# A change to a kernel

A Trainium2 kernel in raw Bass. Each change is traced through the code before it is run; then its result is given, and at the end why.

## The inputs

From the reference program:

~~~python
kernel_name = 'mk_gnn_preln_d4_gnn_r32_1f10a5'
~~~

The reference program's inputs, by name, type and shape:

~~~text
x: float32 [3125, 32]
src: int32 [53125]
dst: int32 [53125]
edge_attr_16: float32 [53125, 16]
edge_type_20: int32 [53125]
L0_gnn_V1: float32 [8, 32, 32]
L0_gnn_a1: float32 [20, 8]
L0_gnn_loop1: float32 [32, 32]
L0_gnn_b1: float32 [32]
L0_gnn_V2: float32 [8, 32, 32]
L0_gnn_a2: float32 [20, 8]
L0_gnn_loop2: float32 [32, 32]
L0_gnn_b2: float32 [32]
L2_gnn_W1f: float32 [80, 64]
L2_gnn_b1f: float32 [64]
L2_gnn_W2f: float32 [64, 32]
L2_gnn_b2f: float32 [32]
L2_gnn_W1b: float32 [80, 64]
L2_gnn_b1b: float32 [64]
L2_gnn_W2b: float32 [64, 32]
L2_gnn_b2b: float32 [32]
L2_gnn_W1n: float32 [64, 64]
L2_gnn_b1n: float32 [64]
L2_gnn_W2n: float32 [64, 32]
L2_gnn_b2n: float32 [32]
L3_gnn_Wq: float32 [32, 32]
L3_gnn_Wk: float32 [32, 32]
L3_gnn_Wv: float32 [32, 32]
L3_gnn_Wo: float32 [32, 32]
~~~

## The kernel

This version passes the check below. Parts that the changes do not touch are left out, as marked.

~~~python
from contextlib import ExitStack
import concourse.bass as bass
from concourse import mybir
ALU = mybir.AluOpType
ACT = mybir.ActivationFunctionType
F32 = mybir.dt.float32
BF16 = mybir.dt.bfloat16
F16 = mybir.dt.float16
I32 = mybir.dt.int32
U32 = mybir.dt.uint32
AX_X = mybir.AxisListType.X
P = 128
N = 3125
E = 53125
R = 20
NBASIS = 8
F = 32
FE = 16
HID = 64
HEADS, DH = 4, 8
LN_EPS = 1e-5
# ... lines 22 to 37 stand in the diff
BANK = 512
class Steps:
    def __init__(self, eng, sem, base=0):
        self.eng, self.sem, self.base, self.count = eng, sem, base, 0
    def done(self, instruction):
        instruction.then_inc(self.sem, 1)
        self.count += 1
        self.eng.wait_ge(self.sem, self.base + self.count)
# ... lines 46 to 65 left out
def build(nc, a, out):
    ctx = ExitStack()
    def sb(stack, name, shape, dt=F32):
        return stack.enter_context(nc.sbuf_tensor(name, shape, dt))
# ... lines 70 to 72 left out
    def sem(stack, name):
        taken.append(stack.enter_context(nc.semaphore(name)))
        return taken[-1]
    def clear_semaphores():
        with nc.Block() as block:
            @block.gpsimd
            def _(pool):
                numbers = sorted(x.num for x in taken)
# ... lines 81 to 83 left out
                        pool.sem_clear(range(first, n + 1))
                        first = following
# ... lines 86 to 92 stand in the diff
            "src_rows": nc.dram_tensor("source_rows", (T, P), F16, kind="Internal").ap(),
            "kv": nc.dram_tensor("kv_table", (NP_, 2 * F), F32, kind="Internal").ap(),
# ... lines 95 to 98 left out
            "iota": sb(ctx, "iota", [P, P]),
# ... lines 100 to 108 left out
            "dcol": sb(ctx, "dst_columns", [1, 2, T], I32),
# ... lines 110 to 117 left out
        with ExitStack() as with_records:
# ... lines 119 to 124 left out
            with ExitStack() as st:
                front, parts = flow_front(nc, a, s, sb, sem, st)
                sum_layer(nc, a, s, d, sb, ps, sem, parts)
                flow_layer(nc, a, s, d, sb, ps, sem, front)
# ... lines 129 to 134 left out
def sort_edges(nc, a, s, d, sb, ps, sem):
    with ExitStack() as st:
        stage = sb(st, "stage", [EP, EC, REC])
        dst = sb(st, "dst_in", [EP, EC], I32)
        src = sb(st, "src_in", [EP, EC], I32)
# ... lines 140 to 145 stand in the diff
            rank = sb(st2, "rank", [EP, NB, EC])
            blk = sb(st2, "block_of_dst", [EP, EC])
            tmp = sb(st2, "int_scratch", [EP, EC], I32)
            tmp2 = sb(st2, "int_scratch2", [EP, EC], I32)
            below = sb(st2, "strictly_below", [P, P])
            run = sb(st2, "running_counts", [EP, NB + 1])
            cnt = sb(st2, "block_counts", [EP, NB])
            tot = sb(st2, "total_counts", [EP, NB])
            toti = sb(st2, "total_counts_int", [EP, NB], I32)
            tiles = sb(st2, "block_tiles", [EP, NB])
# ... lines 156 to 161 stand in the diff
            pcol = ps(st2, "p_column", [P, BANK])
            pdb = ps(st2, "p_block_of_tile", [P, BANK])
            loaded = sem(st2, "dst_loaded")
            staged = sem(st2, "edges_loaded")
            consts = sem(st2, "consts")
# ... lines 167 to 169 left out
            tmap = sem(st2, "tile_map_ready")
            recs = sem(st2, "records_zeroed")
# ... lines 172 to 187 stand in the diff
                    pool.memset(s["ident"][:], 0.0).then_inc(consts, 1)
                    pool.memset(s["identb"][:], 0.0).then_inc(consts, 1)
                    pool.memset(s["ones"][:], 1.0).then_inc(consts, 1)
                    pool.memset(below[:], 0.0).then_inc(consts, 1)
                    pool.iota(s["iota"][:], pattern=[[1, P]], base=0, channel_multiplier=0,
                              allow_small_or_imprecise_dtypes=True).then_inc(consts, 1)
                    pool.iota(s["iotab"][:], pattern=[[1, P]], base=0, channel_multiplier=0,
# ... lines 195 to 201 stand in the diff
                    pool.affine_select(out=below[:], in_=below[:], compare_op=ALU.is_ge, fill=1.0, base=0,
                                       pattern=[[-1, P]], channel_multiplier=1).then_inc(consts, 1)
                    pool.memset(s["rec"][:], 0.0).then_inc(recs, 1)
                    pool.wait_ge(recs, 1)
                    pool.memset(s["rec"][:, :, DSTL:DSTL + 1], -1.0).then_inc(recs, 1)
# ... lines 207 to 219 stand in the diff
                        last = dve.tensor_scalar(mask[:, b, :], blk[:], float(b), None, ALU.is_equal)
                    v.done(last)
                    m2 = mask[:].rearrange("p b c -> p (b c)")
                    v.done(dve.tensor_tensor_scan(rank[:].rearrange("p b c -> p (b c)"), m2, m2, 0.0,
                                                  ALU.add, ALU.max))
                    v.done(dve.memset(run[:, 0:1], 0.0))
                    v.done(dve.tensor_copy(run[:, 1:NB + 1], rank[:, :, EC - 1]))
                    dve.tensor_tensor(cnt[:], run[:, 1:NB + 1], run[:, 0:NB], ALU.subtract)\
# ... lines 228 to 233 stand in the diff
                    v.done(dve.tensor_copy(toti[:], tot[:]))
                    v.done(dve.tensor_scalar(toti[:], toti[:], 7, None, ALU.arith_shift_right))
                    v.done(dve.tensor_copy(tiles[:], toti[:]))
                    v.done(dve.tensor_tensor_scan(upto[:], tiles[:], tiles[:], 0.0, ALU.add, ALU.max))
                    v.done(dve.tensor_tensor(off[:], upto[:], tiles[:], ALU.subtract))
                    v.done(dve.scalar_tensor_tensor(out=off[:], in0=off[:], scalar=float(P),
# ... lines 240 to 243 left out
                    for b in range(NB):
                        last = dve.scalar_tensor_tensor(out=rank[:, b, :], in0=rank[:, b, :],
                                                        scalar=off[:, b:b + 1], in1=mask[:, b, :],
                                                        op0=ALU.add, op1=ALU.mult)
                    v.done(last)
                    v.done(dve.tensor_reduce(blk[:], rank[:].rearrange("p b c -> p c b"), AX_X, ALU.add))
                    v.done(dve.tensor_copy(tmp[:], blk[:]))
                    v.done(dve.tensor_scalar(tmp2[:], tmp[:], P - 1, None, ALU.bitwise_and))
# ... lines 252 to 260 stand in the diff
                    dve.tensor_scalar(s["any_tile"][:], tiles[0:1, :], 1.0, None, ALU.min)
                    v.done(dve.tensor_scalar(tot[0:1, :], upto[0:1, :], -1.0, 0.0, ALU.add, ALU.max))
                    dve.tensor_scalar(s["last_tile"][:], tot[0:1, :], float(OW), None, ALU.mult)
                    dve.tensor_scalar(s["dcol"][:, 0, :], dblk, float(F), None, ALU.mult)
# ... lines 265 to 271 stand in the diff
                              skip_group_check=True).then_inc(counts_ready, 1)
                    pe.wait_ge(cols, 1)
                    pe.matmul(pcol[0:NB, 0:1], upto[0:1, :], s["ones"][0:1, 0:1], start=True, stop=True)\
                        .then_inc(cols, 1)
                    pe.wait_ge(tmap, 1)
# ... lines 277 to 335 stand in the diff
                @block.sync
                def _(sp):
                    front["sp"](sp)
    with ExitStack() as st:
        f = sb(st, "index_scratch", [P, T])
        back = sem(st, "records_back")
        vs = sem(st, "index_steps")
        with nc.Block() as block:
# ... lines 344 to 350 stand in the diff
                dve.wait_ge(back, 16)
                v.done(dve.tensor_copy(s["dstl"][:], s["rec"][:, :, DSTL]))
                v.done(dve.tensor_copy(s["idx_src"][:], s["rec"][:, :, SRC]))
                v.done(dve.tensor_scalar(f[:], s["rec"][:, :, SRC], float(R), None, ALU.mult))
                v.done(dve.tensor_tensor(s["idx_msg"][:], f[:], s["rec"][:, :, TYPE], ALU.add))
def norm_vector(dve, s, v, ln_var, ln_std):
# ... lines 357 to 364 left out
    dve.tensor_scalar(stat[:, 1, :], stat[:, 0, :], 1.0 / F, LN_EPS, ALU.mult, ALU.add).then_inc(ln_var, 1)
    dve.wait_ge(ln_std, 1)
    v.done(dve.reciprocal(stat[:, 3, :], stat[:, 2, :]))
    v.done(dve.scalar_tensor_tensor(out=h3, in0=c3, scalar=0.0, in1=bc(3), op0=ALU.max, op1=ALU.mult))
# ... lines 369 to 380 left out
def copy_transposed(eng, copy, s, pt, turned, taken):
    for c in range((NB + 3) // 4):
        n = min(4 * P, NP_ - 4 * P * c)
        eng.wait_ge(turned, c + 1)
        copy(s["hT"][0:F, 4 * P * c:4 * P * c + n], pt[c % 2][0:F, 0:n]).then_inc(taken, 1)
TURNS = (NB + 3) // 4
def relation_weights(a, sb, sem, st, layer):
    V = sb(st, f"basis{layer}", [F, NBASIS, F])
    coef = sb(st, f"coef{layer}", [F, R * NBASIS])
    W = sb(st, f"w_rel{layer}", [F, R, F])
    Wt = sb(st, f"w_rel_term{layer}", [F, R, F])
    w_in, wstep, w_ready = (sem(st, f"{n}{layer}") for n in ("w_in", "wsteps", "w_ready"))
    def load(sp):
        sp.dma_start(V[:], a[f"L0_gnn_V{layer}"].rearrange("b i o -> i b o")).then_inc(w_in, 16)
        sp.dma_start(coef[:], a[f"L0_gnn_a{layer}"].rearrange("(z r) b -> z (r b)", z=1)
                     .to_broadcast([F, R * NBASIS])).then_inc(w_in, 16)
    def make(eng):
# ... lines 398 to 407 left out
        eng.sem_inc(w_ready, 1)
    return W, load, make, w_ready
def table_stage(nc, a, s, d, sb, ps, sem, st, layer, W, w_ready):
# ... lines 411 to 413 left out
    py = [[ps(st, f"p_message{layer}{i}{j}", [P, BANK]) for j in range(2)] for i in range(2)]
# ... lines 415 to 430 left out
    def dve_part(dve, beside=lambda b: None):
# ... lines 432 to 437 left out
        dve.sem_inc(h_ready, 1)
# ... lines 439 to 445 left out
    def act_part(act, beside=lambda b: None):
        if layer == 1:
            norm_scalar(act, s, ln_var, ln_std)
        for b in range(NB):
# ... lines 450 to 452 left out
            act.copy(y[b % 2][:, half:2 * half], py[b % 2][1][:, 0:half]).then_inc(got[1], 1)
# ... lines 454 to 468 left out
RG, RPT, RBUFS = 11, 3, 4
RGT = RG - RPT
RGROUPS = T // RG
# ... lines 472 to 475 left out
def edge_rows(s, d, sb, sem, st, pt):
    srcf = sb(st, "source_centred", [P, T])
    typf = sb(st, "type_float", [P, T])
    turned = [sb(st, f"{n}_turned", [P, CHUNKS, P], F16) for n in ("src", "type")]
    ready, done, copied, out = (sem(st, f"edge_rows_{n}") for n in ("ready", "done", "copied", "out"))
    def dve_part(dve):
        dve.tensor_scalar(srcf[:], s["rec"][:, :, SRC], float(-MIDDLE), None, ALU.add).then_inc(ready, 1)
        dve.tensor_copy(typf[:], s["rec"][:, :, TYPE]).then_inc(ready, 1)
# ... lines 484 to 506 left out
def add_up_pass(nc, a, s, d, sb, ps, sem, k, init, finish):
    name = f"rel{k}"
    with ExitStack() as st:
        acc = ps(st, f"{name}_acc", [P, 2 * BANK])
        parts = init(st, acc)
        with ExitStack() as st1:
            rows = [sb(st1, f"{name}_rows{b}", [P, RGT, F]) for b in range(RBUFS)]
            hot = [sb(st1, f"{name}_onehot{b}", [P, RG, P]) for b in range(RBUFS)]
            srcs = [sb(st1, f"{name}_sources{b}", [P, RW], F16) for b in range(RBUFS)]
            typs = [sb(st1, f"{name}_types{b}", [R, RW], F16) for b in range(RBUFS)]
            which = [sb(st1, f"{name}_source_onehot{b}", [P, NB, RW], BF16) for b in range(2)]
# ... lines 518 to 526 stand in the diff
            pz = ps(st1, f"p_{name}_terms", [P, 2 * BANK])
            pc = ps(st1, f"p_{name}_coef", [P, BANK])
            gathered = s["moved"][name]
            edge_in = [sem(st1, f"{name}_edge_rows_in{b}") for b in range(RBUFS)]
            (rows_used, hot_ready, which_ready, kinds_ready, pick_done, pick_taken, coef_done, coef_taken, z_done, z_taken,
             msg_ready, used, basis_in, parts_ready, steps) = (
                sem(st1, f"{name}_{n}") for n in
# ... lines 534 to 536 left out
            edges = edge_rows(s, d, sb, sem, st1, pz) if k == 1 else None
            with nc.Block() as block:
                @block.gpsimd
                def _(pool):
                    if k == 1:
                        pool.iota(s["node"][:], pattern=[[P, NB]], base=-MIDDLE, channel_multiplier=1,
                                  allow_small_or_imprecise_dtypes=True).then_inc(parts_ready, 1)
                        pool.iota(s["lane"][:], pattern=[[1, 1]], base=0, channel_multiplier=1,
                                  allow_small_or_imprecise_dtypes=True).then_inc(parts_ready, 1)
                    for g in range(RGROUPS):
                        b = g % RBUFS
                        if g >= RBUFS:
                            pool.wait_ge(rows_used, g - RBUFS + 1)
                        for t in range(RGT):
                            pool.indirect_dma_start(
                                out=rows[b][:, t, :], out_offset=None, in_=d["messages"],
                                in_offset=bass.IndirectOffsetOnAxis(
                                    ap=s["idx_msg"][:, g * RG + t:g * RG + t + 1], axis=0)).then_inc(gathered[b], 16)
# ... lines 555 to 561 stand in the diff
                        edges["sp"](sp)
                    parts["sp"](sp)
                    for g in range(RGROUPS):
                        b = g % RBUFS
                        if g >= RBUFS:
                            sp.wait_ge(which_ready, g - RBUFS + 1)
                            sp.wait_ge(kinds_ready, g - RBUFS + 1)
                        at = (g * RG + RGT) * P
                        for n, x, m in (("src_rows", srcs, P), ("type_rows", typs, R)):
                            sp.dma_start(x[b][:], d[n].rearrange("(z t) e -> z (t e)", z=1)[:, at:at + RW]
                                         .to_broadcast([m, RW])).then_inc(edge_in[b], 16)
                @block.vector
                def _(dve):
# ... lines 575 to 578 left out
                    v.done(dve.tensor_tensor(s["sq"][:], s["xc"][:], top(s["xc"][:]), ALU.subtract))
                    for j, n in enumerate(("h", "xc", "sq")):
# ... lines 581 to 586 stand in the diff
                        dve.wait_ge(parts_ready, 3)
                    def onehots(g):
                        b = g % RBUFS
                        if g >= RBUFS:
                            dve.wait_ge(used, g - RBUFS + 1)
                        for t in range(RG):
                            last = dve.tensor_scalar(hot[b][:, t, :], s["iota"][:],
                                                     s["dstl"][:, g * RG + t:g * RG + t + 1], None, ALU.is_equal)
                        last.then_inc(hot_ready, 1)
                    def sources(g):
                        b = g % RBUFS
                        dve.wait_ge(edge_in[b], 32 * (g // RBUFS) + 32)
                        if g >= 2:
                            dve.wait_ge(pick_done, g - 1)
                        for c in range(NB):
                            last = dve.tensor_scalar(which[g % 2][:, c, :], srcs[b][:], s["node"][:, c:c + 1], None,
# ... lines 603 to 608 stand in the diff
                            .then_inc(kinds_ready, 1)
                    def weigh(g):
                        dve.wait_ge(z_done, g + 1)
                        dve.wait_ge(coef_taken, g + 1)
# ... lines 613 to 639 stand in the diff
                        act.wait_ge(pick_done, g + 1)
                        if g >= 2:
                            act.wait_ge(z_done, g - 1)
                        act.copy(gT[g % 2][:], pp[g % 2][0:3 * F, 0:RW]).then_inc(pick_taken, 1)
# ... lines 644 to 646 left out
                        act.copy(coef[g % 2][:].rearrange("p t b -> p (t b)"), pc[:, 0:RPT * NBASIS])\
                            .then_inc(coef_taken, 1)
                @block.tensor
                def _(pe):
# ... lines 651 to 663 stand in the diff
                        for c in range(NB):
                            last = pe.matmul(pp[g % 2][0:3 * F, 0:RW], hs[:, c].rearrange("p k f -> p (k f)"),
                                             which[g % 2][:, c, :], start=(c == 0), stop=(c == NB - 1))
                        last.then_inc(pick_done, 1)
                    def gathered_messages(g):
                        b = g % RBUFS
                        pe.wait_ge(hot_ready, g + 1)
                        pe.wait_ge(gathered[b], 16 * RGT * (g // RBUFS) + 16 * RGT)
# ... lines 672 to 692 left out
                    def picked_messages(g):
                        pe.wait_ge(msg_ready, g + 1)
                        for t in range(RPT):
                            last = add(g, RGT + t, msg[g % 2][:, t, :])
                        last.then_inc(used, 1)
                    for g in range(RGROUPS):
# ... lines 699 to 707 stand in the diff
    for bank in banks:
        pe.matmul(bank, s["ones"][0:1, :], zeros[0:1, :], start=True, stop=True, skip_group_check=True)
def relational_layers(nc, a, s, d, sb, ps, sem):
    def layer(k, after, load=None, **more):
# ... lines 712 to 728 left out
    def after_first(st, acc):
        with ExitStack() as st2:
            front = table_stage(nc, a, s, d, sb, ps, sem, st2, 2, W, w_ready)
# ... lines 732 to 744 left out
        layer(1, after_first, load=load_weights, dve=make_weights)
    layer(2, lambda st, acc: residual_norm(nc, s, d, sb, ps, sem, "a", acc))
def residual_norm(nc, s, d, sb, ps, sem, tag, acc):
    with ExitStack() as st:
        vs, ln_var, ln_std, h_ready, h_out = (sem(st, f"{n}_{tag}") for n in
                                              ("res_steps", "ln_var", "ln_std", "h_ready", "h_out"))
        with nc.Block() as block:
            @block.vector
            def _(dve):
# ... lines 754 to 756 left out
                dve.sem_inc(h_ready, 1)
# ... lines 758 to 766 left out
def sum_layer(nc, a, s, d, sb, ps, sem, more):
# ... lines 768 to 770 left out
    GT = G - PT
    with ExitStack() as st:
# ... lines 773 to 776 left out
        with ExitStack() as st2:
            rows = [sb(st2, f"sum_rows{b}", [P, GT, F]) for b in range(bufs)]
            ibuf = [sb(st2, f"sum_index{b}", [P, GT], U32) for b in range(bufs)]
# ... lines 780 to 788 left out
            indexed, hot_ready, which_ready, used, go, pick_done, pick_taken, src_used = (
                sem(st2, f"sum_{n}") for n in ("indexed", "onehot_ready", "source_onehot_ready", "used", "waits",
                                               "pick_done", "pick_taken", "sources_used"))
            with nc.Block() as block:
                @block.gpsimd
                def _(pool):
                    more["pool"](pool)
                    with pool.Fori(0, rounds) as i:
                        for b in range(bufs):
                            pool.wait_ge(indexed, i * bufs + b + 1)
                            pool.sem_inc(go, 1)
                            for t in range(GT):
                                pool.indirect_dma_start(
                                    out=rows[b][:, t, :], out_offset=None, in_=d["nodes"],
                                    in_offset=bass.IndirectOffsetOnAxis(ap=ibuf[b][:, t:t + 1], axis=0))\
                                    .then_inc(gathered[b], 16)
                @block.sync
                def _(sp):
                    with sp.Fori(0, rounds) as i:
                        for b in range(bufs):
                            sp.wait_ge(src_used, i * bufs + b + 1)
                            sp.dma_start(srcs[b][:], d["src_rows"].rearrange("(z t) e -> z (t e)", z=1)
                                         [:, bass.ds((i * bufs + b) * (G * P) + GT * P, PT * P)]
                                         .to_broadcast([P, PT * P])).then_inc(src_in[b], 16)
                    more["sp"](sp)
                @block.vector
                def _(dve):
                    dve.sem_inc(src_used, bufs)
# ... lines 817 to 820 left out
                    for i in range(rounds):
                        for b in range(bufs):
                            g = i * bufs + b
                            dve.wait_ge(used, g + 1)
                            dve.tensor_copy(ibuf[b][:], s["idx_src"][:, bass.ds(g * G, GT)]).then_inc(indexed, 1)
                            for t in range(G):
                                here = hot[b][:, t, :] if t < GT else hotb[b][:, t - GT, :]
                                iota = s["iota"] if t < GT else s["iotab"]
# ... lines 829 to 838 left out
                            dve.sem_inc(src_used, 1)
                    more["dve"](dve)
                @block.scalar
                def _(act):
                    for i in range(rounds):
                        for b in range(bufs):
                            act.wait_ge(pick_done, i * bufs + b + 1 + 2)
                            act.copy(picked[b % 2][:], pp[b % 2][:, 0:PT * 3 * F]).then_inc(pick_taken, 1)
                @block.tensor
                def _(pe):
                    pe.sem_inc(used, bufs)
                    pe.sem_inc(pick_done, 2)
                    pe.wait_ge(zeroed, 2)
                    clear_acc(pe, s, zeros, [acc[:, 0:BANK], acc[:, BANK:2 * BANK]])
                    regs = [pe.alloc_register(f"sum_col{t}") for t in range(G)]
                    for i in range(rounds):
                        for b in range(bufs):
# ... lines 856 to 866 left out
                            for t in range(GT):
                                col = pe.snap(regs[t], min_val=0, max_val=(NB - 1) * F)
# ... lines 869 to 871 left out
                            for t in range(PT):
                                col = pe.snap(regs[GT + t], min_val=0, max_val=(NB - 1) * F)
# ... lines 874 to 882 left out
def flow_front(nc, a, s, sb, sem, st):
# ... lines 884 to 900 left out
    def sp_part(sp):
# ... lines 902 to 906 left out
        sp.dma_start(W1[2 * F:2 * F + FE, 0:HID], w1f[2 * F:2 * F + FE, :]).then_inc(w_in, 16)
        sp.dma_start(W1[2 * F:2 * F + FE, HID:2 * HID], w1b[2 * F:2 * F + FE, :]).then_inc(w_in, 16)
        sp.dma_start(W1[XW - 1:XW, 0:HID], to_row(a["L2_gnn_b1f"])).then_inc(w_in, 16)
        sp.dma_start(W1[XW - 1:XW, HID:2 * HID], to_row(a["L2_gnn_b1b"])).then_inc(w_in, 16)
        sp.dma_start(b2[:, 0:F], to_row(a["L2_gnn_b2f"]).to_broadcast([P, F])).then_inc(w_in, 16)
        sp.dma_start(b2[:, F:2 * F], to_row(a["L2_gnn_b2b"]).to_broadcast([P, F])).then_inc(w_in, 16)
# ... lines 913 to 937 left out
    def pool_part(pool):
        pool.iota(f["iotaj"][:], pattern=[[1, QJ]], base=0, channel_multiplier=0,
                  allow_small_or_imprecise_dtypes=True).then_inc(const, 1)
    return f, {"sp": sp_part, "dve": dve_part, "pool": pool_part}
def flow_layer(nc, a, s, d, sb, ps, sem, front):
    G = 4
    rounds = T // G // BUFS
    stage = stages(rounds)
    with ExitStack() as st:
        W1, W2, b2, Wn1, bn1, Wn2, total, zeros, iotaj, srcj, qm = (
            front[n] for n in ("W1", "W2", "b2", "Wn1", "bn1", "Wn2", "total", "zeros", "iotaj", "srcj", "qm"))
        back = sb(st, "backward_sums", [P, QJ])
        accF = ps(st, "flow_acc_fwd", [P, 2 * BANK])
        accB = ps(st, "flow_acc_bwd", [P, 2 * BANK])
        with ExitStack() as st2:
            ibuf = [sb(st2, f"flow_index{b}", [P, G], U32) for b in range(BUFS)]
            hot = [sb(st2, f"flow_onehot{b}", [P, G, P], BF16) for b in range(BUFS)]
            X = [sb(st2, f"flow_x{b}", [P, G, XW]) for b in range(BUFS)]
# ... lines 956 to 973 left out
            with nc.Block() as block:
                @block.gpsimd
                def _(pool):
                    with pool.Fori(0, rounds) as i:
                        for b in range(BUFS):
                            pool.wait_ge(indexed, i * BUFS + b + 1)
                            pool.sem_inc(go, 1)
                            for t in range(G):
                                pool.indirect_dma_start(
                                    out=X[b][:, t, 0:F], out_offset=None, in_=d["nodes"],
                                    in_offset=bass.IndirectOffsetOnAxis(ap=ibuf[b][:, t:t + 1], axis=0))\
                                    .then_inc(gathered[b], 16)
                @block.vector
                def _(dve):
# ... lines 988 to 991 left out
                    def indices_and_onehots(i, g, b):
                        dve.wait_ge(used, g + 1)
                        dve.tensor_copy(ibuf[b][:], s["idx_src"][:, bass.ds(g * G, G)]).then_inc(indexed, 1)
# ... lines 995 to 1000 left out
                    def messages(i, g, b):
                        dve.wait_ge(m_done, g + 1)
                        dve.tensor_tensor(M[b][:, 0], pH[:, 0:2 * G * F].rearrange("p (t f) -> p t f", f=2 * F),
                                          b2[:].unsqueeze(1).to_broadcast([P, G, 2 * F]), ALU.add).then_inc(m_taken, 1)
                        source_onehot(g, b, 0)
                        dve.wait_ge(m_taken, g + 2)
                        dve.tensor_scalar(M[b][:, 0], M[b][:, 0], 0.0, None, ALU.max).then_inc(ms, 1)
                        source_onehot(g, b, 1)
                        dve.wait_ge(ms, g * MS + 1)
                        dve.tensor_tensor(M[b][:, 1], M[b][:, 0], top(M[b][:, 0]), ALU.subtract).then_inc(ms, 1)
                        source_onehot(g, b, 2)
                        dve.wait_ge(ms, g * MS + 2)
                        dve.tensor_tensor(M[b][:, 2], M[b][:, 1], top(M[b][:, 1]), ALU.subtract).then_inc(ms, 1)
                        source_onehot(g, b, 3)
                        for k in range(3):
                            if k == 2:
                                dve.wait_ge(ms, g * MS + MS)
                            last = dve.tensor_tensor(
                                S[b][:, :, k, :].rearrange("p t (q f) -> p t q f", q=4),
                                top(M[b][:, k])[:, :, F:2 * F].unsqueeze(2).to_broadcast([P, G, 4, F]),
                                qm[:, bass.ds(g * G, G), :].unsqueeze(3).to_broadcast([P, G, 4, F]), ALU.mult)
                        last.then_inc(msg_ready, 1)
# ... lines 1023 to 1027 left out
                def _(act):
                    def edges(i, g, b):
                        act.wait_ge(xt_done, g + 1)
                        act.copy(X[b][:, :, 2 * F:XW], s["rec"][:, bass.ds(g * G, G), 0:FE + 1]).then_inc(ea_copied, 1)
                    def onehots(i, g, b):
                        act.wait_ge(ot_done, g + 1)
                        act.copy(OT[:].rearrange("p t e -> p (t e)"), pOT[:, 0:G * P]).then_inc(ot_copied, 1)
# ... lines 1035 to 1041 left out
                    def inputs(i, g, b):
                        act.wait_ge(xt_done, g + 1 + BUFS)
                        act.copy(XT[:], pXT[0:XW, :]).then_inc(xt_copied, 1)
# ... lines 1045 to 1052 left out
                def _(pe):
                    regs = [[pe.alloc_register(f"flow_col{b}{t}") for t in range(G)] for b in range(BUFS)]
                    def col(b, t):
# ... lines 1056 to 1101 left out
                    pe.sem_inc(used, BUFS)
                    pe.sem_inc(xt_done, BUFS)
                    pe.sem_inc(m_taken, 1)
# ... lines 1105 to 1117 left out
        with ExitStack() as st2:
# ... lines 1119 to 1126 left out
            with nc.Block() as block:
                @block.vector
                def _(dve):
                    v = Steps(dve, vs)
                    dve.tensor_copy(back[:], accB[:, 0:QJ]).then_inc(b_ready, 1)
# ... lines 1132 to 1191 left out
def attention_layer(nc, a, s, d, out, sb, ps, sem):
    with ExitStack() as st:
# ... lines 1194 to 1200 left out
        with ExitStack() as st2:
# ... lines 1202 to 1209 left out
            with nc.Block() as block:
                @block.gpsimd
                def _(pool):
                    pool.memset(pick[:], 0.0).then_inc(pre, 1)
                    for k in range(3):
                        pool.wait_ge(pre, k + 1)
                        pool.affine_select(out=pick[:], in_=pick[:], compare_op=ALU.not_equal, fill=1.0,
                                           base=-k * G * HEADS, pattern=[[-1, G * HEADS], [0, P]],
                                           channel_multiplier=1).then_inc(pre, 1)
# ... lines 1219 to 1257 left out
        with ExitStack() as st2:
            PR = 4
            ibuf = [sb(st2, f"att_index{b}", [P, G], U32) for b in range(BUFS)]
# ... lines 1261 to 1332 left out
                    def messages(i, g, b):
                        dve.wait_ge(e_ready, g + 1)
                        v = Steps(dve, mst, g * 2)
                        v.done(dve.tensor_tensor(msg[b][:, 0, :, 0:F].rearrange("p t (h e) -> p t h e", e=DH),
                                                 KV[b][:, :, F:2 * F].rearrange("p t (h e) -> p t h e", e=DH),
                                                 msg[b][:, 0, :, F:OW].unsqueeze(3).to_broadcast([P, G, HEADS, DH]),
                                                 ALU.mult))
                        split_parts(dve, v, msg[b][:]).then_inc(mparts_ready, 1)
# ... lines 1341 to 1474 left out
                    v.done(dve.tensor_copy(dblk[:, 0:T], s["dcol"][:, 1, :]))
# ... lines 1476 to 1569 left out
~~~

## The check

Each version is built for the chip and then run in the instruction-level simulator with its race detector on. The run must end, and the outputs must be finite and agree with the reference within bounds. A version can fail by a data race, a semaphore race, a deadlock, NaN or inf, wrong values, a read of memory that it has not written, or a refusal by the build. The simulator fills memory that was never written with NaN and refuses most reads of bytes that still belong to an earlier tile.

## Change 1, to the kernel above

~~~diff
--- before.py
+++ after.py
@@ -22,16 +22,16 @@
 NB = (N + P - 1) // P
 NP_ = NB * P
 LAST = N - (NB - 1) * P
-EP, EC = 125, 425
-assert EP * EC == E
+EP = P
+EC = (E + P - 1) // P
+FULL = EC - 1
+REST = E - P * FULL
 G = 8
 BUFS = 5
 T = ((E - NB) // P + NB + BUFS * G - 1) // (BUFS * G) * (BUFS * G)
 ROUNDS = T // G // BUFS
 ONE, DSTL, SRC, TYPE, REC = FE, FE + 1, FE + 2, FE + 3, FE + 4
-SG = 5
-SB = 5
-assert EC % (SG * SB) == 0
+SB = 4
 QJ = (NB // 4) * P + LAST
 NEG = -1.0e30
 OW = F + HEADS
@@ -86,7 +86,7 @@
         taken.clear()
     with ctx:
         d = {
-            "sorted": nc.dram_tensor("sorted_edges", (T * P, REC), F32, kind="Internal").ap(),
+            "sorted": nc.dram_tensor("sorted_edges", ((T + 1) * P, REC), F32, kind="Internal").ap(),
             "messages": nc.dram_tensor("message_table", (NP_ * R, F), F32, kind="Internal").ap(),
             "nodes": nc.dram_tensor("node_table", (NP_, F), F32, kind="Internal").ap(),
             "type_rows": nc.dram_tensor("type_rows", (T, P), F16, kind="Internal").ap(),
@@ -140,6 +140,7 @@
         typ = sb(st, "type_in", [EP, EC], I32)
         row = sb(st, "sorted_row", [EP, EC], U32)
         counts_ready = sem(st, "counts_ready")
+        records_staged = sem(st, "records_staged")
         W, load_weights, make_weights, w_ready = relation_weights(a, sb, sem, st, 1)
         with ExitStack() as st2:
             mask = sb(st2, "block_mask", [EP, NB, EC])
@@ -156,6 +157,9 @@
             upto = sb(st2, "tiles_up_to_block", [EP, NB])
             off = sb(st2, "block_offset", [EP, NB])
             uptoc = sb(st2, "tiles_up_to_block_col", [NB, 1])
+            spare = sb(st2, "spare_row", [P, 1])
+            extra = sb(st2, "extra_row", [P, 1])
+            padded = sem(st2, "padding_set")
             assert T <= NB * F
             tno, past, dblk = s["xc"][0:NB, 0:T], s["sq"][0:NB, 0:T], s["h"][0:1, 0:T]
             pcnt = ps(st2, "p_counts", [P, BANK])
@@ -172,16 +176,25 @@
             with nc.Block() as block:
                 @block.sync
                 def _(sp):
-                    sp.dma_start(dst[:], a["dst"].rearrange("(p c) -> p c", p=EP)).then_inc(loaded, 16)
-                    sp.dma_start(src[:], a["src"].rearrange("(p c) -> p c", p=EP)).then_inc(staged, 16)
-                    sp.dma_start(typ[:], a["edge_type_20"].rearrange("(p c) -> p c", p=EP)).then_inc(staged, 16)
-                    sp.dma_start(stage[:, :, 0:FE], a["edge_attr_16"].rearrange("(p c) f -> p c f", p=EP))\
+                    whole = slice(0, P * FULL)
+                    rest = slice(P * FULL, E)
+                    column = lambda x: x[rest].rearrange("(p c) -> p c", c=1)
+                    sp.dma_start(dst[:, 0:FULL], a["dst"][whole].rearrange("(p c) -> p c", p=P)).then_inc(loaded, 16)
+                    sp.wait_ge(padded, 4)
+                    sp.dma_start(dst[0:REST, FULL:EC], column(a["dst"])).then_inc(loaded, 16)
+                    sp.dma_start(src[:, 0:FULL], a["src"][whole].rearrange("(p c) -> p c", p=P)).then_inc(staged, 16)
+                    sp.dma_start(typ[:, 0:FULL], a["edge_type_20"][whole].rearrange("(p c) -> p c", p=P))\
                         .then_inc(staged, 16)
+                    sp.dma_start(stage[:, 0:FULL, 0:FE], a["edge_attr_16"][whole, :].rearrange("(p c) f -> p c f", p=P))\
+                        .then_inc(staged, 16)
+                    sp.dma_start(src[0:REST, FULL:EC], column(a["src"])).then_inc(staged, 16)
+                    sp.dma_start(typ[0:REST, FULL:EC], column(a["edge_type_20"])).then_inc(staged, 16)
+                    sp.dma_start(stage[0:REST, FULL, 0:FE], a["edge_attr_16"][rest, :]).then_inc(staged, 16)
                     load_weights(sp)
                     sp.wait_ge(recs, 2)
-                    sp.dma_start(d["sorted"].rearrange("(p t) w -> p (t w)", p=P),
+                    sp.dma_start(d["sorted"][0:T * P, :].rearrange("(p t) w -> p (t w)", p=P),
                                  s["rec"][:].rearrange("p t w -> p (t w)")).then_inc(pads, 16)
-                    sp.wait_ge(staged, 48)
+                    sp.wait_ge(staged, 96)
                     sp.wait_ge(pads, 16)
                 @block.gpsimd
                 def _(pool):
@@ -195,7 +208,9 @@
                               allow_small_or_imprecise_dtypes=True).then_inc(consts, 1)
                     pool.iota(tno, pattern=[[1, T]], base=0, channel_multiplier=0,
                               allow_small_or_imprecise_dtypes=True).then_inc(consts, 1)
-                    pool.wait_ge(consts, 7)
+                    pool.iota(spare[:], pattern=[[1, 1]], base=T * P, channel_multiplier=1,
+                              allow_small_or_imprecise_dtypes=True).then_inc(consts, 1)
+                    pool.wait_ge(consts, 8)
                     for m in (s["ident"], s["identb"]):
                         pool.affine_select(out=m[:], in_=m[:], compare_op=ALU.not_equal, fill=1.0, base=0,
                                            pattern=[[-1, P]], channel_multiplier=1).then_inc(consts, 1)
@@ -207,13 +222,17 @@
                     make_weights(pool)
                 @block.scalar
                 def _(act):
-                    act.wait_ge(staged, 48)
-                    act.copy(stage[:, :, SRC], src[:])
-                    act.copy(stage[:, :, TYPE], typ[:])
+                    act.wait_ge(staged, 96)
+                    act.copy(stage[:, :, SRC], src[:]).then_inc(records_staged, 1)
+                    act.copy(stage[:, :, TYPE], typ[:]).then_inc(records_staged, 1)
                 @block.vector
                 def _(dve):
                     v = Steps(dve, vstep)
-                    dve.wait_ge(loaded, 16)
+                    dve.memset(dst[:, FULL:EC], NP_).then_inc(padded, 1)
+                    dve.memset(src[:, FULL:EC], 0).then_inc(padded, 1)
+                    dve.memset(typ[:, FULL:EC], 0).then_inc(padded, 1)
+                    dve.memset(stage[:, FULL, :], 0.0).then_inc(padded, 1)
+                    dve.wait_ge(loaded, 32)
                     v.done(dve.tensor_scalar(tmp[:], dst[:], 7, None, ALU.arith_shift_right))
                     v.done(dve.tensor_copy(blk[:], tmp[:]))
                     for b in range(NB):
@@ -228,6 +247,7 @@
                         .then_inc(counts_ready, 1)
                     v.done(dve.tensor_scalar(tmp2[:], dst[:], P - 1, None, ALU.bitwise_and))
                     v.done(dve.tensor_copy(stage[:, :, DSTL], tmp2[:]))
+                    dve.wait_ge(padded, 4)
                     v.done(dve.memset(stage[:, :, ONE:ONE + 1], 1.0))
                     dve.wait_ge(counts_ready, 2)
                     v.done(dve.tensor_scalar(tot[:], pcnt[0:EP, 0:NB], float(P - 1), None, ALU.add))
@@ -252,9 +272,14 @@
                     v.done(dve.tensor_scalar(tmp[:], tmp[:], 7, None, ALU.arith_shift_right))
                     v.done(dve.scalar_tensor_tensor(out=row[:], in0=tmp2[:], scalar=float(T), in1=tmp[:],
                                                     op0=ALU.mult, op1=ALU.add))
+                    dve.wait_ge(consts, 11)
+                    v.done(dve.tensor_copy(extra[:], dst[:, FULL:EC]))
+                    v.done(dve.scalar_tensor_tensor(out=extra[:], in0=extra[:], scalar=float(NP_), in1=spare[:],
+                                                    op0=ALU.is_ge, op1=ALU.mult))
+                    v.done(dve.tensor_tensor(row[:, FULL:EC], row[:, FULL:EC], extra[:], ALU.add))
                     dve.wait_ge(cols, 2)
                     v.done(dve.tensor_copy(uptoc[:], pcol[0:NB, 0:1]))
-                    dve.wait_ge(consts, 10)
+                    dve.wait_ge(consts, 11)
                     dve.tensor_scalar(past, tno, uptoc[:, 0:1], None, ALU.is_ge).then_inc(tmap, 1)
                     dve.wait_ge(tmap, 2)
                     v.done(dve.tensor_scalar(dblk, pdb[0:1, 0:T], float(NB - 1), None, ALU.min))
@@ -265,7 +290,7 @@
                     dve.tensor_scalar(s["dcol"][:, 1, :], dblk, 1.0, None, ALU.mult)
                 @block.tensor
                 def _(pe):
-                    pe.wait_ge(consts, 10)
+                    pe.wait_ge(consts, 11)
                     pe.wait_ge(counts_ready, 1)
                     pe.matmul(pcnt[:, 0:NB], s["ones"][0:EP, :], cnt[:], start=True, stop=True)
                     pe.matmul(pcnt[:, NB:2 * NB], below[0:EP, :], cnt[:], start=False, stop=True,
@@ -277,59 +302,24 @@
                     pe.matmul(pdb[0:1, 0:T], s["ones"][0:NB, 0:1], past, start=True, stop=True)\
                         .then_inc(tmap, 1)
         with ExitStack() as st2:
-            sbuf = [sb(st2, f"scatter_rows{g}", [EP, SG, REC]) for g in range(SB)]
-            ibuf = [sb(st2, f"scatter_index{g}", [EP, SG], U32) for g in range(SB)]
             sent = s["moved"]["sort"]
-            rows_ready = sem(st2, "rows_ready")
-            index_ready = sem(st2, "index_ready")
-            go = sem(st2, "scatter_waits")
             front = table_stage(nc, a, s, d, sb, ps, sem, st2, 1, W, w_ready)
             with nc.Block() as block:
                 @block.gpsimd
                 def _(pool):
-                    with pool.Fori(0, EC // (SG * SB)) as it:
-                        for g in range(SB):
-                            pool.wait_ge(rows_ready, it * SB + g + 1)
-                            pool.sem_inc(go, 1)
-                            pool.wait_ge(index_ready, it * SB + g + 1)
-                            pool.sem_inc(go, 1)
-                            for c in range(SG):
-                                pool.indirect_dma_start(
-                                    out=d["sorted"], out_offset=bass.IndirectOffsetOnAxis(ap=ibuf[g][:, c:c + 1], axis=0),
-                                    in_=sbuf[g][:, c, :], in_offset=None).then_inc(sent[g], 16)
+                    pool.wait_ge(records_staged, 2)
+                    for c in range(EC):
+                        pool.indirect_dma_start(
+                            out=d["sorted"], out_offset=bass.IndirectOffsetOnAxis(ap=row[:, c:c + 1], axis=0),
+                            in_=stage[:, c, :], in_offset=None).then_inc(sent[c % SB], 16)
                     for g in range(SB):
-                        pool.wait_ge(sent[g], 16 * SG * (EC // (SG * SB)))
-                AHEAD = 3
-                def share(copy):
-                    def beside(b):
-                        if b % 2 and b // 2 < (AHEAD - 1) * SB:
-                            copy(1 + b // 2 // SB, b // 2 % SB)
-                    assert NB // 2 >= (AHEAD - 1) * SB
-                    return beside
+                        pool.wait_ge(sent[g], 16 * len(range(g, EC, SB)))
                 @block.scalar
                 def _(act):
-                    def copy(i, g):
-                        if not (isinstance(i, int) and i == 0):
-                            act.wait_ge(sent[g], i * (16 * SG))
-                        act.copy(sbuf[g][:], stage[:, bass.ds((i * SB + g) * SG, SG), :]).then_inc(rows_ready, 1)
-                    for g in range(SB):
-                        copy(0, g)
-                    front["act"](act, share(copy))
-                    with act.Fori(AHEAD, EC // (SG * SB)) as it:
-                        for g in range(SB):
-                            copy(it, g)
+                    front["act"](act)
                 @block.vector
                 def _(dve):
-                    def copy(i, g):
-                        if not (isinstance(i, int) and i == 0):
-                            dve.wait_ge(sent[g], i * (16 * SG))
-                        dve.tensor_copy(ibuf[g][:], row[:, bass.ds((i * SB + g) * SG, SG)]).then_inc(index_ready, 1)
-                    for g in range(SB):
-                        copy(0, g)
-                    front["dve"](dve, share(copy))
-                    with dve.Fori(AHEAD, EC // (SG * SB)) as it:
-                        for g in range(SB):
-                            copy(it, g)
+                    front["dve"](dve)
                 @block.tensor
                 def _(pe):
                     front["pe"](pe)
@@ -344,7 +334,7 @@
             @block.sync
             def _(sp):
                 sp.dma_start(s["rec"][:].rearrange("p t w -> p (t w)"),
-                             d["sorted"].rearrange("(p t) w -> p (t w)", p=P)).then_inc(back, 16)
+                             d["sorted"][0:T * P, :].rearrange("(p t) w -> p (t w)", p=P)).then_inc(back, 16)
             @block.vector
             def _(dve):
                 v = Steps(dve, vs)
@@ -518,9 +508,10 @@
             kinds = [sb(st1, f"{name}_type_onehot{b}", [R, RW]) for b in range(2)]
             gT = [sb(st1, f"{name}_picked{b}", [3 * F, RW], BF16) for b in range(2)]
             coef = [sb(st1, f"{name}_coef{b}", [P, RPT, NBASIS]) for b in range(2)]
-            terms = sb(st1, f"{name}_terms", [P, RPT, NBASIS, F])
+            terms = sb(st1, f"{name}_terms", [P, RPT, F, NBASIS])
             msg = [sb(st1, f"{name}_messages{b}", [P, RPT, F]) for b in range(2)]
-            V = sb(st1, f"{name}_basis_parts", [3 * F, 3, NBASIS * F])
+            V = sb(st1, f"{name}_basis_parts", [3 * F, 3, F * NBASIS])
+            Vin = sb(st1, f"{name}_basis", [3 * F, NBASIS * F])
             ab = sb(st1, f"{name}_type_coef", [R, NBASIS])
             hs = sb(st1, f"{name}_h_parts", [P, NB, 3, F], BF16)
             pp = [ps(st1, f"p_{name}_picked{b}", [P, BANK]) for b in range(2)]
@@ -555,7 +546,7 @@
                 @block.sync
                 def _(sp):
                     for j in range(3):
-                        sp.dma_start(V[j * F:(j + 1) * F, 0, :].rearrange("i (b o) -> i b o", o=F),
+                        sp.dma_start(Vin[j * F:(j + 1) * F, :].rearrange("i (b o) -> i b o", o=F),
                                      a[f"L0_gnn_V{k}"].rearrange("b i o -> i b o")).then_inc(basis_in, 16)
                     sp.dma_start(ab[:], a[f"L0_gnn_a{k}"]).then_inc(basis_in, 16)
                     if k == 1:
@@ -581,6 +572,8 @@
                         last = dve.tensor_copy(hs[:, :, j, :], top(s[n][:]).rearrange("p (b f) -> p b f", f=F))
                     v.done(last)
                     dve.wait_ge(basis_in, 64)
+                    v.done(dve.tensor_copy(V[:, 0, :].rearrange("p (o b) -> p o b", b=NBASIS),
+                                           Vin[:].rearrange("p (b o) -> p o b", o=F)))
                     v.done(split_parts(dve, v, V[:]))
                     dve.sem_inc(parts_ready, 1)
                     if k == 1:
@@ -603,6 +596,7 @@
                                                      ALU.is_equal)
                         last.then_inc(which_ready, 1)
                     def types(g):
+                        dve.wait_ge(edge_in[g % RBUFS], 32 * (g // RBUFS) + 32)
                         if g >= 2:
                             dve.wait_ge(coef_done, g - 1)
                         dve.tensor_scalar(kinds[g % 2][:], typs[g % RBUFS][:], s["lane"][0:R, 0:1], None, ALU.is_equal)\
@@ -613,27 +607,28 @@
                         if g >= 1:
                             dve.wait_ge(msg_ready, g)
                         dve.tensor_tensor(terms[:], pz[:, 0:RPT * NBASIS * F]
-                                          .rearrange("p (t b f) -> p t b f", b=NBASIS, f=F),
-                                          coef[g % 2][:].unsqueeze(3).to_broadcast([P, RPT, NBASIS, F]), ALU.mult)\
+                                          .rearrange("p (t f b) -> p t f b", b=NBASIS, f=F),
+                                          coef[g % 2][:].unsqueeze(2).to_broadcast([P, RPT, F, NBASIS]), ALU.mult)\
                             .then_inc(z_taken, 1)
                     def messages(g):
                         dve.wait_ge(z_taken, g + 1)
                         if g >= 2:
                             dve.wait_ge(used, g - 1)
-                        dve.tensor_reduce(msg[g % 2][:], terms[:].rearrange("p t b f -> p t f b"), AX_X, ALU.add)\
+                        dve.tensor_reduce(msg[g % 2][:], terms[:], AX_X, ALU.add)\
                             .then_inc(msg_ready, 1)
                     for g in range(RGROUPS):
                         onehots(g)
+                        if g >= 2:
+                            weigh(g - 2)
+                        types(g)
+                        if g >= 2:
+                            messages(g - 2)
                         sources(g)
-                        if g >= 1:
-                            weigh(g - 1)
-                        types(g)
-                        if g >= 1:
-                            messages(g - 1)
                         if g == 0 and "dve" in parts:
                             parts["dve"](dve)
-                    weigh(RGROUPS - 1)
-                    messages(RGROUPS - 1)
+                    for g in range(RGROUPS - 2, RGROUPS):
+                        weigh(g)
+                        messages(g)
                 @block.scalar
                 def _(act):
                     for g in range(RGROUPS):
@@ -651,13 +646,13 @@
                     if k == 1:
                         edges["pe"](pe)
                     parts["pe"](pe)
-                    regs = [[pe.alloc_register(f"{name}_col{i}{t}") for t in range(RG)] for i in range(2)]
+                    regs = [[pe.alloc_register(f"{name}_col{i}{t}") for t in range(RG)] for i in range(3)]
                     def add(g, t, rhs):
-                        col = pe.snap(regs[g % 2][t], min_val=0, max_val=(NB - 1) * F)
+                        col = pe.snap(regs[g % 3][t], min_val=0, max_val=(NB - 1) * F)
                         return pe.matmul(acc[:, bass.ds(col, F)], hot[g % RBUFS][:, t, :], rhs,
                                          start=False, stop=True, skip_group_check=True)
                     def pick(g):
-                        pe.load(regs[g % 2], s["dcol"][0:1, 0, g * RG:(g + 1) * RG])
+                        pe.load(regs[g % 3], s["dcol"][0:1, 0, g * RG:(g + 1) * RG])
                         pe.wait_ge(which_ready, g + 1)
                         if g >= 2:
                             pe.wait_ge(pick_taken, g - 1)
@@ -699,9 +694,10 @@
                         pick(g)
                         gathered_messages(g)
                         coefficients(g)
+                        if g >= 2:
+                            picked_messages(g - 2)
                         basis_products(g)
-                        if g >= 1:
-                            picked_messages(g - 1)
+                    picked_messages(RGROUPS - 2)
                     picked_messages(RGROUPS - 1)
         finish(st, acc)
 def clear_acc(pe, s, zeros, banks):
~~~

### Trace

1. The diff, in order.
- Constants: EP=128, EC=(53125+127)//128=416, FULL=415, REST=5, SB=4; SG goes.
- `sorted` gains P rows; `records_staged`, `spare`, `extra`, `padded` are new.
- SP loads: whole columns, then a five-edge remainder; `staged` target 96, `loaded` 32.
- Pool: iota into `spare`; `consts` totals become 8 and 11.
- Act: two increments of `records_staged`. DVE: four padding memsets, then a correction of `row`.
- Scatter: Pool sends straight from `stage` and `row`; the staging copies and `rows_ready`, `index_ready`, `go` go.
- Read-back is limited to `[0:T * P, :]`.
- Relational pass: `terms` and `V` become output-major, `Vin` is new, `types` waits on `edge_in`, DVE lags by two groups, PE has three register sets and `picked_messages(g - 2)`.

2. Constants. NB=25, NP_=3200, and T=(414+25+39)//40*40=440. Whole columns hold 128*415=53120 edges and the remainder holds 5, total 53125. `dst[:, 0:FULL]` is [128,415], the remainder [5,1], and the attribute remainder [5,16] on both sides. Shapes agree.

3. Can the column-415 memset land after the remainder DMA? DVE issues four memsets, each with `.then_inc(padded, 1)`, before any wait. SP does `sp.wait_ge(padded, 4)` before the remainder of `dst` and before every `src`, `typ` and `stage` load. Only the first `dst` load runs beside them, on columns 0 to 414. The bytes are disjoint, and no cycle exists because the memsets wait for nothing.

4. Does `loaded` mix increments? Two DMAs give 16 each and `dve.wait_ge(loaded, 32)` asks for the whole total. The Trainium skill's DMA page warns that only a full count tells that data landed; 32 is that count. The six staged DMAs likewise give 96, which both SP and Act await.

5. Is `stage[:, :, DSTL]` written before the row memset has completed, since `dve.wait_ge(padded, 4)` comes later? `loaded` at 32 includes the remainder DMA, issued after SP saw `padded` at 4. The memsets have therefore finished when DVE passes `loaded`. The ONE memset is ordered as well. Act's SRC and TYPE writes follow `staged` at 96, which also lies behind `padded`.

6. `consts`: four memsets and three iotas made 7; `spare` makes 8, and three affine selects make 11. Pool waits 8 before the selects; DVE and PE wait 11. `spare` is thus written before `extra` multiplies by it.

7. Where does a padded edge go? `dst`=3200, shifted by 7, gives block 25. Blocks compared are 0 to 24, so all masks are 0, neither counts nor scan change, and `(rank+off)*mask` sums to 0. `tmp2` and `tmp` are 0, so `row`=0. `extra` = (3200>=3200)*(56320+p), so lane p goes to 56320+p. Lanes 0 to 4 hold real destinations below 3200, so `extra`=0. The highest row is 56447 in a table of 56448 rows. All values are below 2^24, which the Trainium skill gives as exact in VectorE's fp32. Each dependent step goes through `v.done`. Only rows below 56320 are read back, and those are zero-filled first through `pads`.

8. Does Pool read `stage` or `row` too early? The waits removed were on copies that no longer exist. Act's writes are covered by `pool.wait_ge(records_staged, 2)`; DVE's `row` and `stage` writes stand in the previous block. Both tensors belong to `st`, which stays open. No later block-two line printed writes either. Trips: c=0 increments sent[0], c=207 sent[3], c=415 sent[3]; each semaphore receives 104 increments of 16, and the wait is 1664. Rows are distinct within and across DMAs.

9. The kernel's own throttling of the scatter also goes: the loop issues 416 DMAs with no wait between them. Is that a hang? The Trainium skill names descriptor overflow on the Pool queue for complex patterns. Each DMA here is the same 128-row form, with no wait inside the loop that another engine must satisfy, and nothing printed shows a queue bound being broken. This remains a residual risk.

10. Output-major `V`. `Vin` is loaded by three DMAs, with `ab` the fourth, and `basis_in` 64 covers them. DVE copies b,o to o,b under `v.done`, then splits. The basis matmul lines are left out; 256 columns per tile are kept, 768 in all. `weigh` views z as (t,f,b), coef is broadcast over f, and `messages` reduces the innermost b into [P,3,32]. These agree. One input of the multiply is in PSUM, which is legal, and three free dimensions remain. `Vin` adds 1024 bytes per partition, small.

11. `types(g)` now precedes `sources(g)`. It waits `edge_in[b]` for 32*(g//4)+32, so both rows have landed. SP refills b only after both `which_ready` and `kinds_ready` reached the earlier group. At g=4 SP needs 1 and 1; the wait then is 64. No later DMA can fill the count.

12. Does the two-group lag deadlock? g=0: DVE makes hot, kinds, which; PE does pick, coefficients, basis 0. g=1: DVE makes the same; PE gets to basis 1, which must respect `pz` being read by weigh(0) (its wait line is left out). g=2: DVE onehots(2) needs nothing, weigh(0) needs z_done 1, which exists; types(2) needs coef_done 1, messages(0) follows. PE then finishes basis 1, picks 2, and takes picked(0).
Middle g=20: onehots waits used 17, that is picked(16), done in PE trip 18 behind messages(16) of DVE trip 18. weigh(18) waits z_done 19; PE trip 18 needs which 19 and weigh(17), both earlier. messages(18) waits used 17. PE trip 20 picked(18) needs msg_ready 19, from DVE trip 20.
Tail: PE trip 39 takes picked(37) from DVE trip 39, basis 39 follows weigh(38), then weigh(39), messages(39), picked(38), picked(39). No cycle.

13. Reuse under the longer lag. `pick(g)` loads regs[g%3], last used by picked(g-3) in PE trip g-1. `hot` has four slots guarded by `used`; `msg[g%2]` waits used g-1; `terms` waits msg_ready g. Thirty-three registers replace 22; the Trainium skill gives no limit, and nothing printed refuses them.

14. Weighing: no race, starvation or layout error survives. The riskiest new access is Pool's direct scatter from `stage` and `row`, with `pool.wait_ge(records_staged, 2)` for Act's writes and DVE's writes in the previous block. The scatter without waits in its loop, the register count and the unseen basis lines leave some doubt. The forecast is a pass.

Verdict before the run: it passes the check (chance of passing: 82 in 100).

### Result

The version passed the check. It also gave the right result on a Trainium2 chip.

## Why change 1 passed

A near version failed with a data race:

~~~text
RaceCondition: Single-core race (core 0)
READ(rel1_types0) without proper synchronization with prior op WRITE(rel1_types0) that updates rel1_edge_rows_in0 to 32, but this READ only waited on rel1_edge_rows_in0 >= 0. The prior op is SDMA packets on HWDGE queue of SP (qSPDynamicHW) engines 0,1,2,3,4,5,6,7,8,9 (#52 on engine 0).
Prior Instruction I-2999 :  SP DMACopy out=[dt.float16@rel1_types0_set:[[384, 20], [1, 384]]] in=[dt.float16@type_rows_set+1024:[[0, 20], [1, 384]]] queue=qSPDynamicHW mode=Copy oob_is_err=True cce_op=AluOpType.bypass single_packet=False ant_dge_precooked=True  update:S[rel1_edge_rows_in0]+=16
[cut]
~~~

From that version to this one:

~~~diff
--- before.py
+++ after.py
@@ -597,4 +597,5 @@
                         last.then_inc(which_ready, 1)
                     def types(g):
+                        dve.wait_ge(edge_in[g % RBUFS], 32 * (g // RBUFS) + 32)
                         if g >= 2:
                             dve.wait_ge(coef_done, g - 1)
~~~

The place that the near version shows is `types(g)`. In the kernel before the change, `sources(g)` came first on the same DVE stream, and its `dve.wait_ge(edge_in[b], 32 * (g // RBUFS) + 32)` held DVE until both the source and the type rows had landed. Change 1 puts `types(g)` ahead of `sources(g)`, so that wait comes too late for `typs`. The added `dve.wait_ge(edge_in[g % RBUFS], 32 * (g // RBUFS) + 32)` restores it.

The near version lacks exactly this line. Its message names a read of `rel1_types0` that waited only for `rel1_edge_rows_in0 >= 0`, against the SP write that raises the semaphore to 32. The source offset 1024 is `RGT` * P = 8 * 128, so this is group 0.

With the line, group 0 waits for 32, two DMAs of 16. Group 4, the next in slot 0, waits for 64, and SP refills that slot only after `which_ready` and `kinds_ready` reach 1.

The rule is from the skill's DMA page: only the full completion count shows that data landed, and here two DMAs make 32. The order of calls is from the code. The page leaves such a read open to stale bytes on silicon; the near version on a chip is not run.

The trace in hindsight. The forecast was right. Step 11 decided it: it saw that `types(g)` now precedes `sources(g)` and closed the read with the added wait, 32 at group 0 and 64 at group 4. Step 14 named the scatter as riskiest, while the near version shows the type rows as a place that fails without its line. One detail is loose: step 7 says the rows below 56320 are zero-filled, but `pool.memset(s["rec"][:, :, DSTL:DSTL + 1], -1.0)` sets their DSTL column to -1.0 before SP copies `rec` out; the conclusion does not change. Steps 10 and 12 rested on left-out lines, the basis matmuls and the wait for `pz`; steps 9 and 13 left the scatter of 416 DMAs with no wait between them and the 33 registers open. The simulator pass and the right result on the chip settle these for this kernel and its inputs.

To carry over. When a call is moved ahead of another on the same engine, check which DMA completion waits inside the other call also covered the moved call's reads, and that the moved call now waits for the full count itself.
